# A change to a kernel

A Trainium2 kernel in raw Bass. Each change is traced through the code before it is run; then its result is given, and at the end why.

## The kernel

This version passes the check below. Parts that the changes do not touch are left out, as marked.

~~~python
import concourse.bass as bass
from concourse import mybir
from contextlib import ExitStack
F32 = mybir.dt.float32
BF16 = mybir.dt.bfloat16
I32 = mybir.dt.int32
FP8 = mybir.dt.float8e4
ALU = mybir.AluOpType
ACT = mybir.ActivationFunctionType
AX = mybir.AxisListType
P = 128
B, S, E = 8, 256, 512
NH, DH = 16, 32
HC = E // P
HPC = P // DH
NCH = S // P
# ... lines 17 to 27 left out
XB = NCH * E // MXB
# ... lines 29 to 35 left out
W_SLOPE = 2.0 ** 22 * 0.8125
W_BASE = 2.0 ** 23 * 0.5625 * W_UNIT
W_LOW = -6.0 * W_UNIT
W_HIGH = (2.0 ** 23 * 2.1875 + 6.0) * W_UNIT
INV_A = float((254 - 4) << 23)
ACT_MAX = 7.5 * 2.0 ** -6
W_OUT = 1.0 / (4.0 * W_UNIT)
A_OUT = 16.0
PW = 1024
# ... lines 45 to 51 stand in the diff
    def at(self, step, k):
        return step * self.per + k + 1
    def two_back(self, step, k):
        first = isinstance(step, int) and step == 0
        return self.at(step, max(k - 1, 0) if first else k - 1)
    def unit(self, w):
        return self.at(w, 1)
    def unit_before(self, w, n):
        return self.at(0, 0) if isinstance(w, int) and w < n else self.at(w, 1 - n)
class Chain:
    def __init__(self, eng, sem, per):
        self.eng, self.sem, self.per = eng, sem, per
        self.base = self.k = self.before = 0
    def link(self, ins):
        self.tag(ins)
        self.wait()
# ... lines 68 to 81 left out
def kernel_body(nc, x, ctx_in, wi, bi, wf, bf, ln_scale, w_gate, w_up, w_down,
                                              out):
    x_v = x.rearrange("b (c p) e -> b p c e", p=P)
# ... lines 85 to 92 left out
    with ExitStack() as st:
        def sb(name, shape, dt=F32):
            return st.enter_context(nc.sbuf_tensor(name, shape, dt))
        def sem(name):
            return st.enter_context(nc.semaphore(name))
        def stage(name, per=1):
            stages.append(Stage(sem(name), per))
            return stages[-1]
        x1_dram = nc.dram_tensor("x1_scratch", [TILES, P, E], F32, kind="Internal").ap()
# ... lines 102 to 109 left out
        lns = sb("lns", [P, E])
# ... lines 111 to 113 left out
        WuT = sb("WuT", [P, HC, INNER], BF16)
        WdT = sb("WdT", [P, IC, E], BF16)
        qTa = sb("qTa", [P, B, HC, S])
        kTa = sb("kTa", [P, B, HC, S])
        early = sb("early", [P, 4 * NCH * E])
        def early_part(i):
            return early[:, i * NCH * E:(i + 1) * NCH * E].rearrange("p (c e) -> p c e", c=NCH)
        xt = [early_part(p) for p in range(2)]
        ct = [early_part(2 + p) for p in range(2)]
# ... lines 123 to 129 stand in the diff
        rt1 = sb("rt1", [P, NCH])
        nm1 = sb("nm1", [P, NCH])
        nb1 = sb("nb1", [P, NCH])
        gT = sb("gT", [P, NCH + 1, P])
        movt = sb("movt", [P, HPC, HC * P], BF16)
        statt = sb("statt", [P, HPC, P], BF16)
        g5b = sb("g5b", [P, HC, P])
        ctc = sb("ctc", [P, E])
        qs = [sb(f"qs{p}", [P, HC, P]) for p in range(2)]
# ... lines 139 to 163 left out
        x8 = sb("x8", [P, NCH * E], FP8)
        xc = sb("xc", [P, NCH * E], BF16)
# ... lines 166 to 179 left out
        xqT = [spent_b[:, :, c * E:(c + 1) * E] for c in range(NCH)]
        sg = spent(0)
        pr = spent(1)
        x1r = [spent(2)[:, k * E:(k + 1) * E] for k in range(2)]
        yo = [spent(3)[:, k * E:(k + 1) * E] for k in range(2)]
        ya = [spent(4)[:, k * E:(k + 1) * E] for k in range(2)]
        pTs = [spent(5)[:, k * E:(k + 1) * E].bitcast(BF16) for k in range(2)]
        pc = [spent(6)[:, k * E:(k + 1) * E].bitcast(BF16) for k in range(2)]
        pd = [spent(7)[:, k * E:(k + 1) * E].bitcast(BF16) for k in range(2)]
        tail = [slice(k * E, (k + 1) * E) for k in range(2)]
# ... lines 190 to 215 left out
        tr_done = stage("tr_done", 2)
# ... lines 217 to 229 left out
        w_ld = [sem(f"w_ld{p}") for p in range(2)]
        y_ready = stage("y_ready")
        pow_ready = stage("pow_ready")
        m_ready = stage("m_ready")
        wn_ready = stage("wn_ready")
        wq_ready = stage("wq_ready")
        wT_mm = stage("wT_mm")
        wT_ev = stage("wT_ev")
# ... lines 238 to 244 stand in the diff
        qs_ready = stage("qs_ready")
        state_mm = stage("state_mm")
        state_ev = stage("state_ev")
        qk_done = stage("qk_done", 8)
        d_mm = stage("d_mm", 8)
        d_exp = stage("d_exp", 8)
        c_ready = stage("c_ready", 8)
        h_done = stage("h_done", 8)
        inter_done = stage("inter_done")
        h_ev = stage("h_ev", 2)
        sq_ready = stage("sq_ready")
        hv_ready = stage("hv_ready")
# ... lines 257 to 263 stand in the diff
        xn_ready = stage("xn_ready")
        xc_ready = stage("xc_ready")
        xq_ready = stage("xq_ready")
        xqT_mm = stage("xqT_mm")
        xqT_ev = stage("xqT_ev")
        gate_done = stage("gate_done", 2)
        up_done = stage("up_done", 2)
        silu_done = stage("silu_done", 2)
# ... lines 272 to 289 left out
        def spread(ap, n, width=MXB):
            return ap.unsqueeze(2).broadcast_to([P, n, width])
        def settle(eng):
            eng.sem_inc(waits_carried, 1)
        def pipeline(chain, eng, step):
            step(0, 0, 0, True, False)
            with eng.Fori(0, B // 2 - 1) as i:
                for q in range(2):
                    if chain and q == 0:
                        chain.enter(i)
                    step(2 * i + q + 1, 1 - q, i + q, False, False)
                if chain:
                    chain.again()
            if chain:
                chain.leave(B // 2 - 1)
            step(B - 1, 1, B // 2 - 1, False, True)
        def pipeline2(chain, eng, step):
            step(0, 0, 0, True, False)
            step(1, 1, 0, False, False)
            with eng.Fori(0, B // 2 - 2) as i:
                for q in range(2):
                    if chain and q == 0:
                        chain.enter(i)
                    step(2 * i + q + 2, q, i + 1, False, False)
                if chain:
                    chain.again()
            if chain:
                chain.leave(B // 2 - 2)
            step(B - 2, 0, B // 2 - 1, False, False)
            step(B - 1, 1, B // 2 - 1, False, True)
# ... lines 320 to 322 left out
        def _(sp):
# ... lines 324 to 328 left out
            def load_x(b, p):
                sp.dma_start(xt[p], x_v[b]).then_inc(x_ld[p], 16)
# ... lines 331 to 339 left out
            def pre_turn(b, p, n):
                sp.wait_ge(tr_done.sem, tr_done.at(b, 1))
                settle(sp)
                load_x(b + 2, p)
                sp.wait_ge(tr_done.sem, tr_done.at(b, 2))
                settle(sp)
                load_c(b + 2, p)
                sp.wait_ge(y_ready.sem, y_ready.unit(b))
                settle(sp)
                load_w(wd_v[b + 2], p, HC)
            with sp.Fori(0, B // 2 - 1) as i:
                for q in range(2):
                    pre_turn(2 * i + q, q, i)
            def load_gate(b):
                load_w(wg_v[b], 0, 2)
            def load_up(b):
# ... lines 356 to 363 stand in the diff
                    r = DROW * (2 * p + c)
                    t = slice(c * P, (c + 1) * P)
                    sp.dma_start(movt[r:r + SPLIT, :, :].rearrange("s j (i t) -> s (j i) t", t=P),
                                 gs_dram[0:SPLIT, rows, t]).then_inc(d_ld[p][c], 16)
                    for s in range(SPLIT):
                        k = r + SPLIT + HC * s
                        sp.dma_start(statt[k:k + HC, :, :],
                                     gs_dram[SPLIT + s, rows, t].rearrange("(j i) t -> i j t", i=HC)).then_inc(d_ld[p][c], 16)
            def load_carry(b):
                for j in range(HPC):
                    src = g5_dram[bass.ts(HPC * b + j, HC), :].rearrange("i t -> (i t)").unsqueeze(0)
                    sp.dma_start(g5b[DH * j:DH * (j + 1), :, :].rearrange("p i t -> p (i t)"),
                                 src.broadcast_to([DH, HC * P])).then_inc(g5b_ld, 16)
            sp.wait_ge(y_ready.sem, y_ready.unit(B - 2))
            load_gate(0)
            sp.wait_ge(y_ready.sem, y_ready.unit(B - 1))
            load_up(0)
            load_ctc(0)
            sp.wait_ge(y_ready.sem, y_ready.unit(B))
            load_gate(1)
            sp.wait_ge(split_ready, 1)
            sp.dma_start(gs_dram.rearrange("s p t -> p s t"), spl[:, :, :]).then_inc(gs_st, 16)
            sp.wait_ge(g5_ready, 1)
            sp.dma_start(g5_dram, g5).then_inc(g5_st, 16)
            sp.wait_ge(dve_init, 1)
            sp.wait_ge(tables_ready, 2)
            sp.wait_ge(gs_st, 16)
            sp.wait_ge(g5_st, 16)
            load_decay(0, 0)
# ... lines 393 to 402 stand in the diff
                if weights:
                    sp.wait_ge(y_ready.sem, y_ready.unit(2 * b + B + 2))
                    settle(sp)
                    load_gate(b + 2)
                sp.wait_ge(d_mm.sem, d_mm.at(b, 1))
                settle(sp)
                load_decay(b + 1, 1 - p)
                sp.wait_ge(qs_ready.sem, qs_ready.at(b, 1))
                settle(sp)
                load_carry(b + 1)
                sp.wait_ge(state_mm.sem, state_mm.at(b, 1))
                settle(sp)
                load_ctc(b + 1)
                if weights:
                    sp.wait_ge(y_ready.sem, y_ready.unit(2 * b + B + 3))
                    settle(sp)
# ... lines 419 to 425 stand in the diff
                    turn(2 * i + q + 1, 1 - q, False, True)
# ... lines 427 to 433 stand in the diff
                sp.dma_start(x1r[p], x1_dram[t]).then_inc(x1_ld[p], 16)
            load_x1(0, 0)
            load_x1(1, 1)
            store_x1(B - 1)
            sp.wait_ge(x1_st, 16 * B + 16)
            with sp.Fori(0, TILES // 2 - 1) as i:
                for p in range(2):
                    sp.wait_ge(y_out.sem, y_out.at(2 * i + p, 1))
                    settle(sp)
# ... lines 443 to 450 left out
        def _(gp):
# ... lines 452 to 458 left out
            ch = Chain(gp, pool_pre_step, 2 * POOL_PRE)
            def rsqrt(chain, dst, src, tmp, mean, negmean, bias):
                settle(gp)
                nc.gpsimd.tensor_scalar(negmean, mean, -1.0, 0.0, ALU.mult, ALU.add)
                chain.link(nc.gpsimd.tensor_scalar(tmp, src, 1.0, LN_EPS, ALU.mult, ALU.add))
                chain.link(nc.gpsimd.tensor_tensor(dst, tmp, mhalf[:, 0:NCH], ALU.pow))
                return nc.gpsimd.tensor_tensor(bias, negmean, dst, ALU.mult)
            def w_back(w, p):
                gp.wait_ge(wn_ready.sem, wn_ready.unit(w))
                settle(gp)
                nc.gpsimd.tensor_tensor(blocks(wq[p][:, :]), blocks(wq[p][:, :]), spread(ws4[p][:, :], UB),
                                        ALU.mult).then_inc(wq_ready.sem, 1)
# ... lines 471 to 475 left out
            def tables():
# ... lines 477 to 489 left out
                nc.gpsimd.tensor_tensor(cen[:, :], cen[:, :], ident[:, :], ALU.add).then_inc(pool_init, 1)
            def gate_weights():
                gp.wait_ge(const_ld, 16 * 5)
                nc.gpsimd.tensor_tensor(wgt[:, HC:2 * HC, :], wgt[:, HC:2 * HC, :], wgt[:, 2 * HC:3 * HC, :],
                                        ALU.add).then_inc(wgt_ready, 1)
            def pre_step(b, p, n, first, last):
                if not last:
                    x_rsqrt(b + 1)
                if first:
                    tables()
                    gate_weights()
                if not first:
                    w_back(b - 1, 1 - p)
            x_rsqrt(0)
            pipeline(ch, gp, pre_step)
            ch = Chain(gp, pool_step, 2 * POOL_LINKS)
            def head_rsqrt(b):
                var, guess, half, root = (sm[:, k] for k in (3, 4, 2, 0))
                gp.wait_ge(he_ready.sem, he_ready.at(b, 1))
                ch.link(nc.gpsimd.tensor_tensor(half, guess, guess, ALU.mult))
                ch.link(nc.gpsimd.tensor_tensor(half, half, var, ALU.mult))
                settle(gp)
                ch.link(nc.gpsimd.tensor_scalar(half, half, -0.5, 1.5, ALU.mult, ALU.add))
                nc.gpsimd.tensor_tensor(root, guess, half, ALU.mult).then_inc(hr_ready.sem, 1)
            def last_power(b, c):
                gp.wait_ge(hv_ready.sem, hv_ready.at(b, 1))
# ... lines 516 to 531 stand in the diff
                rsqrt(ch, rs2[:, :], mv2[:, :, 1], rt2[:, :], mv2[:, :, 0], nm2[:, :],
                      nb2[:, :]).then_inc(rs2_ready.sem, 1)
            def weigh(b, p):
                gp.wait_ge(gT_ev, 1)
                gp.wait_ge(vp_ready.sem, vp_ready.at(b, 1))
                gp.wait_ge(state_mm.sem, state_mm.at(b, 0))
                settle(gp)
                nc.gpsimd.tensor_tensor(vw[:, :, :].rearrange("p (i j) d -> p i j d", j=HPC),
                                        vp[p][:, 0, :, :].rearrange("p (i j) d -> p i j d", j=HPC),
                                        gT[:, NCH, bass.ts(b, NH)].rearrange("p (j i) -> p i j", i=HC).unsqueeze(3)
                                        .broadcast_to([P, HC, HPC, VW]), ALU.mult).then_inc(vw_ready.sem, 1)
            def carry_q(b, p):
                gp.wait_ge(g5b_ld, 16 * HPC * b + 16 * HPC)
                if not (isinstance(b, int) and b < 2):
                    gp.wait_ge(inter_done.sem, inter_done.at(b, -1))
                settle(gp)
                nc.gpsimd.tensor_tensor(qs[p][:, :, :], qTa[:, b, :, P:S], g5b[:, :, :], ALU.mult).then_inc(qs_ready.sem, 1)
            def back_x(b):
                gp.wait_ge(xc_ready.sem, xc_ready.at(b, 1))
                settle(gp)
# ... lines 552 to 576 stand in the diff
                settle(gp)
                nc.gpsimd.tensor_tensor(blocks(pd[h]), blocks(pc[h]),
                                        spread(ps4[h][:, :], PB), ALU.mult).then_inc(pq_ready.sem, 1)
            def add_x1(t, p, n):
                gp.wait_ge(x1_ld[p], 16 * n + 16)
                gp.wait_ge(out_st[p], 16 * n + 16)
                gp.wait_ge(y_ev.sem, y_ev.at(t, 1))
                settle(gp)
                nc.gpsimd.tensor_tensor(yo[p], x1r[p], ya[p], ALU.add).then_inc(y_out.sem, 1)
            back_p(0, 0)
            back_p(0, 1)
            last_power(B - 1, 0)
            back_p(1, 0)
            last_power(B - 1, 1)
            back_p(1, 1)
            add_x1(0, 0, 0)
# ... lines 593 to 599 stand in the diff
            back_x(B - 2)
            add_x1(2, 0, 1)
            for t in range(4, 8):
                back_p(t, 0)
                back_p(t, 1)
                if t == 4:
                    x1_rsqrt(B - 1)
                if t == 6:
                    back_x(B - 1)
# ... lines 609 to 621 left out
            settle(gp)
            nc.gpsimd.tensor_tensor(blocks(pd[1][:, tail[0]]), blocks(pc[1][:, tail[0]]),
                                    spread(ps4[1][:, tail_b[0]], PB // 2), ALU.mult).then_inc(tail_back[0], 1)
        @block.scalar
        def _(act):
# ... lines 627 to 630 left out
            act.dma_start(lns[:, :], ln_scale.rearrange("(a n) -> a n", a=1).broadcast_to([P, E])).then_inc(const_ld, 16)
# ... lines 632 to 638 left out
            def copy_T(b, k):
                act.wait_ge(tr_done.sem, tr_done.at(b, k + 1))
# ... lines 641 to 644 left out
            def round_const(w, p):
                act.wait_ge(pow_ready.sem, pow_ready.unit(w))
                nc.scalar.activation(wm[:, :], wm[:, :], ACT.Identity, scale=W_SLOPE,
                                     bias=wbase[:, 0:1]).then_inc(m_ready.sem, 1)
            def evac_gate_up(w, which, b):
                act.wait_ge(wT_mm.sem, wT_mm.unit(w))
                nc.scalar.activation((WgT, WuT)[which][:, :, bass.ts(b, 2 * P)],
                                     psC[1][:, :].bitcast(BF16).rearrange("p (c t) -> p c t", c=HC),
                                     ACT.Copy).then_inc(wT_ev.sem, 1)
            def evac_down(w, b):
                act.wait_ge(wT_mm.sem, wT_mm.unit(w))
                nc.scalar.activation(WdT[:, bass.ts(b, 2), :].rearrange("p a b -> p (a b)"), psC[1][:, :].bitcast(BF16),
                                     ACT.Copy).then_inc(wT_ev.sem, 1)
            def pre_step(b, p, n, first, last):
# ... lines 659 to 662 left out
                round_const(b, p)
                if not (first or last):
# ... lines 665 to 667 left out
            pipeline(None, act, pre_step)
# ... lines 669 to 683 left out
            gch.link(nc.scalar.activation(ab, ab, ACT.Exp, scale=-1.0))
            nc.scalar.activation(ab, ab, ACT.Ln, bias=ones[:, 0:1]).then_inc(ls_ready, 1)
            def copy_v(b, p, c):
                act.wait_ge(v_mm.sem, v_mm.at(b, c + 1))
                if c == 0:
                    act.wait_ge(h_done.sem, h_done.at(b - 1, 0) if not isinstance(b, int) or b else h_done.at(0, 0))
# ... lines 690 to 692 left out
            round_const(B, 0)
# ... lines 694 to 703 left out
            def head_power(b):
                act.wait_ge(hv_ready.sem, hv_ready.at(b, 1))
                ch.link(nc.scalar.activation(sm[:, 4], sm[:, 3], ACT.Ln))
                nc.scalar.activation(sm[:, 4], sm[:, 4], ACT.Exp, scale=-0.5).then_inc(he_ready.sem, 1)
            def copy_state(b, p):
                if not (isinstance(b, int) and b < 2):
# ... lines 710 to 716 left out
            def copy_h(b, p, c):
                if c == 0 and not (isinstance(b, int) and b < 2):
                    act.wait_ge(hn_ready.sem, hn_ready.at(b, -1))
                if c == 0:
                    act.wait_ge(h_done.sem, h_done.at(b, HPC))
                else:
                    act.wait_ge(inter_done.sem, inter_done.at(b, 1))
                nc.scalar.activation(hf[p][:, c, :, :].rearrange("p (i j) d -> p j i d", j=HPC),
                                     psA[:, :, :].rearrange("p j (i t) -> p j i t", i=HC)[:, :, :, 0:VW],
# ... lines 726 to 732 stand in the diff
                act.wait_ge(xc_ready.sem, xc_ready.at(b, 0))
                for c in range(NCH):
                    last = nc.scalar.activation(xn[:, c, :], x1[:, c, :], ACT.Identity, scale=rs2[:, c:c + 1],
                                                bias=nb2[:, c:c + 1])
                last.then_inc(xn_ready.sem, 1)
            def silu(t, h, first=False):
                act.wait_ge(p_ready.sem, p_ready.at(t, h))
                act.wait_ge(gate_done.sem, gate_done.at(t, h + 1))
                if first:
                    for a in range(PC):
                        last = nc.scalar.activation(sg[:, a * E:(a + 1) * E], psB[a][:, :], ACT.Silu, scale=W_OUT * A_OUT)
                    last.then_inc(silu_done.sem, 1)
                else:
                    nc.scalar.activation(sg, psA[:, 0:PC, :].rearrange("p a b -> p (a b)"), ACT.Silu,
                                         scale=W_OUT * A_OUT).then_inc(silu_done.sem, 1)
            def evac_xq(b):
# ... lines 749 to 785 stand in the diff
                exps(0, k)
            pipeline2(ch, act, step)
            def pT_copy(t, h):
                act.wait_ge(down_done.sem, down_done.two_back(t, h))
                act.wait_ge(pT_mm.sem, pT_mm.at(t, h + 1))
                nc.scalar.activation(pTs[h], psB[h][:, :].bitcast(BF16), ACT.Copy).then_inc(pT_ev.sem, 1)
            def y_copy(t, p):
                act.wait_ge(down_done.sem, down_done.at(t, 2))
# ... lines 794 to 796 left out
            def tile(t, p, moved=None, normed=None):
                for h in range(2):
                    pT_copy(t - 1, h)
                    silu(t, h)
                    if h == 0 and moved is not None:
                        evac_xq(moved)
                if normed is not None:
                    x1_norm(normed)
                y_copy(t - 1, p)
            x1_norm(B - 2)
# ... lines 807 to 822 left out
        def _(ve):
# ... lines 824 to 837 left out
            ch = Chain(ve, dve_pre_step, 2 * DVE_PRE)
# ... lines 839 to 842 left out
            def inverse(s4, inv, magic):
                return nc.vector.tensor_scalar(inv.bitcast(I32), s4.bitcast(I32), -1.0, magic, ALU.mult, ALU.add)
            def w_front(w, p, n):
                ve.wait_ge(w_ld[p], 16 * n + 16)
                ch.link(reduce_blocks(blocks(wraw[p][:, :]), wam[p][:, :]))
                ve.wait_ge(wq_ready.sem, wq_ready.unit_before(w, 2))
                ch.link(power(wam[p][:, :], ws4[p][:, :]))
                ch.link(inverse(ws4[p][:, :], winv[p][:, :], INV_W))
                nc.vector.tensor_tensor(blocks(wy[p][:, :]), blocks(wraw[p][:, :]), spread(winv[p][:, :], UB),
                                        ALU.mult).then_inc(y_ready.sem, 1)
            def w_pow(w, p):
                ve.wait_ge(y_ready.sem, y_ready.unit(w))
                ve.wait_ge(wn_ready.sem, wn_ready.unit_before(w, 1))
                nc.vector.tensor_scalar(wm[:, :].bitcast(I32), wy[p][:, :].bitcast(I32), EXPO, None,
                                        ALU.bitwise_and).then_inc(pow_ready.sem, 1)
            def w_round(w, p):
                ve.wait_ge(m_ready.sem, m_ready.unit(w))
                ch.link(nc.vector.scalar_tensor_tensor(out=wy[p][:, :], in0=wy[p][:, :], scalar=W_LOW, in1=wm[:, :],
                                                       op0=ALU.max, op1=ALU.add))
# ... lines 862 to 864 left out
            def x_stats(b, p, n):
# ... lines 866 to 872 left out
                settle(ve)
# ... lines 874 to 876 left out
            def pre_step(b, p, n, first, last):
                if first:
                    w_front(b, p, n)
                if not last:
                    x_stats(b + 1, *after(p, n))
                if not first:
                    w_front(b, p, n)
                    w_round(b - 1, 1 - p)
                w_pow(b, p)
            x_stats(0, 0, 0)
            pipeline(ch, ve, pre_step)
            ch = Chain(ve, dve_gate_step, 0)
            ch.k = 2
            w_front(B, 0, B // 2)
            w_round(B - 1, 1)
            w_pow(B, 0)
            w_front(B + 1, 1, B // 2)
            ve.wait_ge(hot_step, 2 * NCH * SPLIT)
            nc.vector.tensor_copy(movt[:, :, :].rearrange("p j (i t) -> p j i t", t=P),
                                  hot[:, :].unsqueeze(1).unsqueeze(3).broadcast_to([P, HPC, HC, P])).then_inc(tables_ready, 1)
            ve.wait_ge(ls_ready, 1)
            ch.link(nc.vector.scalar_tensor_tensor(out=f2[:, :], in0=mn[:, :], scalar=-1.0, in1=ab[:, :],
                                                   op0=ALU.mult, op1=ALU.subtract))
            ch.link(nc.vector.tensor_tensor_scan(fc, ones, f2, 0.0, ALU.mult, ALU.add))
            ch.link(nc.vector.tensor_tensor(ga, ig, fc, ALU.subtract))
            ch.link(nc.vector.tensor_tensor_scan(gmx, ga, ga, -3e38, ALU.max, ALU.max))
            nc.vector.tensor_scalar(spl[:, 0, :], gmx, -1.0, None, ALU.mult)
            ch.link(nc.vector.tensor_scalar(ng, gmx, -1.0, None, ALU.mult))
            nc.vector.tensor_tensor(nms, ng, fc, ALU.subtract).then_inc(decay_ready, 1)
            ch.tag(nc.vector.tensor_copy(spl[:, SPLIT, :], ga))
            ch.link(nc.vector.tensor_tensor(f2, ng, spl[:, 0, :], ALU.subtract))
            ch.tag(nc.vector.tensor_tensor(fc, ga, spl[:, SPLIT, :], ALU.subtract))
            ch.link(nc.vector.tensor_copy(spl[:, 1, :], f2))
# ... lines 910 to 915 left out
            w_pow(B + 1, 1)
            w_front(B + 2, 0, B // 2 + 1)
            w_round(B + 1, 1)
            ch = Chain(ve, dve_step, 2 * DVE_LINKS)
            def c_mult(b, n):
                ve.wait_ge(qk_done.sem, qk_done.at(b, n + 1))
                ve.wait_ge(d_exp.sem, d_exp.at(b, n + 1))
                nc.vector.scalar_tensor_tensor(out=DC[n % DCN][:, :], in0=psA[:, n % HPC, :], scalar=float(DH) ** -0.5,
                                               in1=DC[n % DCN][:, :], op0=ALU.mult, op1=ALU.mult).then_inc(c_ready.sem, 1)
            def head_var(b, p):
                n = hf[p][:, :, :, DH]
                ve.wait_ge(h_ev.sem, h_ev.at(b, 2))
                ch.tag(nc.vector.scalar_tensor_tensor(out=sm[:, 0], in0=n, scalar=-1.0, in1=n, op0=ALU.mult, op1=ALU.max))
# ... lines 929 to 931 left out
                ch.link(nc.vector.tensor_tensor(sm[:, 1].rearrange("p c (i j) -> p c i j", j=HPC),
                                                sm[:, 0].rearrange("p c (i j) -> p c i j", j=HPC), low, ALU.max))
                ch.link(nc.vector.tensor_scalar(sm[:, 1], sm[:, 1], EPS, D_MAX, ALU.add, ALU.min))
                nc.vector.scalar_tensor_tensor(out=sm[:, 0], in0=sm[:, 1], scalar=EPS, in1=sm[:, 1],
                                               op0=ALU.mult, op1=ALU.mult)
                ch.link(nc.vector.reduce_sum(sm[:, 2], sq, AX.X))
                nc.vector.scalar_tensor_tensor(out=sm[:, 3], in0=sm[:, 2], scalar=1.0 / DH, in1=sm[:, 0],
                                               op0=ALU.mult, op1=ALU.add).then_inc(hv_ready.sem, 1)
            def head_norm(b, p):
                ve.wait_ge(hr_ready.sem, hr_ready.at(b, 1))
                nc.vector.tensor_tensor(sq.rearrange("p c h d -> p (c h) d"),
                                        hf[p][:, :, :, 0:DH].rearrange("p c h d -> p (c h) d"),
# ... lines 944 to 950 stand in the diff
                settle(ve)
                for c in range(NCH):
                    last = nc.vector.bn_aggr(mv2[:, c, :], st2[:, c, :])
                last.then_inc(mv2_ready.sem, 1)
            def x1_amax(b, chain):
                ve.wait_ge(xn_ready.sem, xn_ready.at(b, 1))
                chain.link(reduce_blocks(blocks(xn.rearrange("p c e -> p (c e)")), xam[:, :]))
                ve.wait_ge(xq_ready.sem, xq_ready.at(b, 0))
                chain.link(power(xam[:, :], xs4[:, :]))
                chain.link(inverse(xs4[:, :], xinv[:, :], INV_A))
            def x1_scale(b, chain):
                settle(ve)
                chain.link(nc.vector.tensor_tensor(blocks(x8[:, :]), blocks(xn.rearrange("p c e -> p (c e)")),
                                                   spread(xinv[:, :], XB), ALU.mult, saturate=False))
            def x1_clamp(b):
                ve.wait_ge(xqT_mm.sem, xqT_mm.at(b, 0))
                settle(ve)
                nc.vector.tensor_scalar(xc[:, :], x8[:, :], ACT_MAX, -ACT_MAX, ALU.min,
                                        ALU.max).then_inc(xc_ready.sem, 1)
            def x1_round(b):
                x1_amax(b, ch)
# ... lines 972 to 1001 stand in the diff
                ve.wait_ge(silu_done.sem, silu_done.at(t, h + 1))
                ve.wait_ge(up_done.sem, up_done.at(t, h + 1))
                if first:
                    for a in range(PC):
                        last = nc.vector.tensor_tensor(pr[:, a * E:(a + 1) * E], sg[:, a * E:(a + 1) * E], psC[a][:, :],
                                                       ALU.mult)
                    last.then_inc(p_ready.sem, 1)
                else:
                    nc.vector.tensor_tensor(pr, sg, psA[:, PC:2 * PC, :].rearrange("p a b -> p (a b)"),
                                            ALU.mult).then_inc(p_ready.sem, 1)
                ve.wait_ge(p_ready.sem, p_ready.at(t, h + 1))
                fch.link(reduce_blocks(blocks(pr), pam[:, :]))
                ve.wait_ge(pq_ready.sem, pq_ready.two_back(t, h))
                fch.link(power(pam[:, :], ps4[h][:, :]))
                inverse(ps4[h][:, :], pinv[:, :], INV_A).then_inc(s4_ready.sem, 1)
                ve.wait_ge(s4_ready.sem, s4_ready.at(t, h + 1))
                settle(ve)
                fch.link(nc.vector.tensor_tensor(blocks(p8), blocks(pr), spread(pinv[:, :], PB), ALU.mult,
                                                 saturate=False))
                settle(ve)
                if last_one:
                    nc.vector.tensor_scalar(pc[h][:, tail[0]], p8[:, tail[0]], ACT_MAX, -ACT_MAX, ALU.min,
                                            ALU.max).then_inc(tail_q, 1)
                    fch.link(nc.vector.tensor_scalar(pc[h][:, tail[1]], p8[:, tail[1]], ACT_MAX, -ACT_MAX, ALU.min,
# ... lines 1026 to 1029 left out
            def tail_end(t):
                ve.wait_ge(pT_mm.sem, pT_mm.two_back(t, 1))
                settle(ve)
                nc.vector.tensor_tensor(blocks(pd[1][:, tail[1]]), blocks(pc[1][:, tail[1]]),
                                        spread(ps4[1][:, tail_b[1]], PB // 2), ALU.mult).then_inc(tail_back[1], 1)
# ... lines 1035 to 1040 left out
                nc.vector.scalar_tensor_tensor(out=yo[1], in0=psC[1][:, :], scalar=(W_OUT * A_OUT) ** 2, in1=x1r[1],
                                               op0=ALU.mult, op1=ALU.add).then_inc(y_out.sem, 1)
            pair(0, 0, first=True)
# ... lines 1044 to 1056 left out
            x1_stats(B - 1)
# ... lines 1058 to 1080 left out
        def _(pe):
            pe.wait_ge(pool_init, 3)
            gate_out = psC[0][:, :].rearrange("p (b c k) -> p b c k", b=B, c=NCH)
            def transpose_q(b, p, first):
                pe.wait_ge(qn_ready.sem, qn_ready.at(b, 1))
                if not first:
# ... lines 1087 to 1091 left out
                last.then_inc(tr_done.sem, 1)
            def transpose_k(b, p, n, first):
                pe.wait_ge(c_ld[p], 16 * n + 16)
                if not first:
# ... lines 1096 to 1100 left out
                last.then_inc(tr_done.sem, 1)
            def gate_bias():
# ... lines 1103 to 1105 left out
                nc.tensor.matmul(psC[0][:, :].rearrange("p (a k) -> p a k", k=GK), ones[0:1, 0:P],
                                 brow[0:1, :].unsqueeze(1).broadcast_to([1, B * NCH, GK]), start=True, stop=False,
                                 skip_group_check=True)
            def gates(b):
                pe.wait_ge(tr_ev.sem, tr_ev.at(b, 2))
                settle(pe)
# ... lines 1112 to 1117 left out
            def w_transpose(w, p, order):
                pe.wait_ge(wT_ev.sem, wT_ev.unit_before(w, 1))
                pe.wait_ge(wq_ready.sem, wq_ready.unit(w))
# ... lines 1121 to 1126 left out
            def pre_step(b, p, n, first, last):
                transpose_q(b, p, first)
                transpose_k(b, p, n, first)
                if first:
# ... lines 1131 to 1145 left out
            def centre(b, c):
# ... lines 1147 to 1150 left out
                settle(pe)
# ... lines 1152 to 1164 left out
            def qk(b, c):
                pe.wait_ge(h_ev.sem, h_ev.at(b, c))
                settle(pe)
# ... lines 1168 to 1174 left out
            def decay(b, p, n):
# ... lines 1176 to 1178 left out
                if not (isinstance(b, int) and b == 0 and n < 2):
                    pe.wait_ge(d_exp.sem, d_exp.at(b, n - 1))
                r = slice(DROW * (2 * p + c), DROW * (2 * p + c + 1))
                nc.tensor.matmul(psB[n % 2][:, :].rearrange("p (i t) -> p i t", i=HC), identb[:, :], mask[:, :].unsqueeze(1).broadcast_to([P, HC, P]),
# ... lines 1183 to 1207 left out
            def x_transpose(b):
                pe.wait_ge(xq_ready.sem, xq_ready.at(b, 1))
                dst = psC[1][:, :].bitcast(BF16)
                for k in range(NCH * HC):
                    last = nc.tensor.transpose(dst[:, k * P:(k + 1) * P], xd[:, k * P:(k + 1) * P], identb[:, :])
                last.then_inc(xqT_mm.sem, 1)
            def decay_qk(b, p):
                decay(b, p, 0)
                qk(b, 0)
                decay(b, p, 1)
            def step(b, p, n, first, last):
                for k in range(HPC):
                    heads(b, p, k)
                decay(b, p, 4)
                decay(b, p, 5)
# ... lines 1223 to 1231 stand in the diff
                for k in range(HPC, 2 * HPC):
                    heads(b, p, k)
                inter(b, p)
                if not last:
                    decay_qk(b + 1, 1 - p)
                    centre(b + 1, 0)
# ... lines 1238 to 1243 stand in the diff
            pe.wait_ge(pool_init, 4)
            centre(0, 0)
            pe.wait_ge(gexp_ready, 2)
            for k in range(NCH + 1):
                src = e2[:, k * P:(k + 1) * P] if k < NCH else wj[:, 0:P]
                last = nc.tensor.transpose(psB[1][:, k * P:(k + 1) * P], src, ident[:, :])
            last.then_inc(gT_mm, 1)
            qk(0, 0)
# ... lines 1252 to 1259 left out
            for b in range(B):
                step(b, b % 2, b // 2, b == 0, b == B - 1)
            def gate(t, b, q, h, free=False):
                if not free:
                    pe.wait_ge(silu_done.sem, silu_done.at(t, h))
                for a in range(PC):
                    for c in range(HC):
                        last = nc.tensor.matmul(psA[:, a, :], xqT[q][:, b, c * P:(c + 1) * P],
                                                WgT[:, c, h * PW + a * E:h * PW + (a + 1) * E],
                                                start=c == 0, stop=c == HC - 1)
                last.then_inc(gate_done.sem, 1)
            def first_half():
                pe.wait_ge(d_exp.sem, d_exp.at(B - 1, 8))
                for a in range(PC):
                    for c in range(HC):
                        last = nc.tensor.matmul(psB[a][:, :], xqT[0][:, 0, c * P:(c + 1) * P], WgT[:, c, a * E:(a + 1) * E],
                                                start=c == 0, stop=c == HC - 1)
# ... lines 1277 to 1282 stand in the diff
                                                start=c == 0, stop=c == HC - 1)
                last.then_inc(up_done.sem, 1)
            def up(t, b, q, h, free=False):
                if not free:
                    pe.wait_ge(p_ready.sem, p_ready.at(t, h))
                for a in range(PC):
                    for c in range(HC):
                        last = nc.tensor.matmul(psA[:, PC + a, :], xqT[q][:, b, c * P:(c + 1) * P],
                                                WuT[:, c, h * PW + a * E:h * PW + (a + 1) * E],
# ... lines 1292 to 1308 left out
            def tile(t, b, q, moved=None, second=False):
                for h in range(2):
                    if not (second and h == 0):
                        p_transpose(t - 1, h)
                    gate(t, b, q, h)
                    if second and h == 0:
                        p_transpose(t - 1, h)
                    up(t, b, q, h)
                    if h == 0 and moved is not None:
                        pe.wait_ge(y_ev.sem, y_ev.at(t - 2, 1))
                        x_transpose(moved)
# ... lines 1320 to 1324 left out
            tile(1, 0, 1, second=True)
            for t in range(2, 10):
                tile(t, t // 2, t % 2, moved={5: B - 2, 9: B - 1}.get(t))
            pe.wait_ge(xqT_ev.sem, xqT_ev.at(B - 1, 1))
# ... lines 1329 to 1367 left out
~~~

## The check

Each version is built for the chip and then run in the instruction-level simulator with its race detector on. The run must end, and the outputs must be finite and agree with the reference within bounds. A version can fail by a data race, a semaphore race, a deadlock, NaN or inf, wrong values, a read of memory that it has not written, or a refusal by the build. The simulator fills memory that was never written with NaN and refuses most reads of bytes that still belong to an earlier tile.

## Change 1, to the kernel above

~~~diff
--- before.py
+++ after.py
@@ -45,7 +45,7 @@
 PC = PW // E
 PK = PW // P
 PB = PW // MXB
-DVE_PRE, DVE_LINKS, FFN_LINKS, POOL_PRE, POOL_LINKS = 4, 17, 6, 2, 6
+DVE_PRE, DVE_LINKS, FFN_LINKS, POOL_PRE, POOL_LINKS = 4, 17, 6, 2, 5
 class Stage:
     def __init__(self, sem, per):
         self.sem, self.per = sem, per
@@ -123,7 +123,6 @@
         sq = early_part(0).rearrange("p c (h d) -> p c h d", d=DH)
         x1 = early_part(1)
         xn = early_part(2)
-        xr = early_part(3)
         stt = sb("stt", [P, NCH, 6])
         mv = sb("mv", [P, NCH, 2])
         rs1 = sb("rs1", [P, NCH])
@@ -238,7 +237,7 @@
         d_ld = [[sem(f"d_ld{p}{c}") for c in range(NCH)] for p in range(2)]
         g5b_ld = sem("g5b_ld")
         ctc_ld = sem("ctc_ld")
-        xr_ld = sem("xr_ld")
+        x_added = sem("x_added")
         v_mm = stage("v_mm", 2)
         vp_ready = stage("vp_ready", 2)
         vw_ready = stage("vw_ready")
@@ -257,7 +256,7 @@
         he_ready = stage("he_ready")
         hr_ready = stage("hr_ready")
         hn_ready = stage("hn_ready")
-        x1_ready = stage("x1_ready")
+        scaled = stage("scaled")
         x1_st = sem("x1_st")
         mv2_ready = stage("mv2_ready")
         rs2_ready = stage("rs2_ready")
@@ -356,8 +355,6 @@
                 load_w(wu_v[b], 1, 2)
             def load_ctc(b):
                 sp.dma_start(ctc[:, :], ctx_v[b][:, 0, :]).then_inc(ctc_ld, 16)
-            def load_xr(b):
-                sp.dma_start(xr, x_v[b]).then_inc(xr_ld, 16)
             def load_decay(b, p):
                 rows = bass.ts(b, NH)
                 for c in range(NCH):
@@ -393,10 +390,8 @@
             load_carry(0)
             sp.wait_ge(y_ready.sem, y_ready.unit(B + 1))
             load_up(1)
-            sp.wait_ge(tr_done.sem, tr_done.at(B - 1, 2))
-            load_xr(0)
             def store_x1(b):
-                sp.wait_ge(x1_ready.sem, x1_ready.at(b, 1))
+                sp.wait_ge(x_added, 16 * b + 16)
                 settle(sp)
                 sp.dma_start(x1_dram[bass.ts(b, NCH)].rearrange("c p e -> p c e"), x1).then_inc(x1_st, 16)
             def turn(b, p, first, weights):
@@ -419,7 +414,6 @@
                     load_up(b + 2)
                 if not first:
                     store_x1(b - 1)
-                    load_xr(b)
             turn(0, 0, True, True)
             with sp.Fori(0, B // 2 - 2) as i:
                 for q in range(2):
@@ -427,7 +421,6 @@
             turn(B - 3, 1, False, True)
             turn(B - 2, 0, False, False)
             store_x1(B - 2)
-            load_xr(B - 1)
             sp.wait_ge(x1_st, 16 * B)
             sp.wait_ge(inter_done.sem, inter_done.at(B - 1, 1))
             def load_x1(t, p):
@@ -516,16 +509,16 @@
                 last = nc.gpsimd.tensor_tensor(sm[:, 0, c, :], sm[:, 3, c, :], mhalf[:, 0:1].broadcast_to([P, NH]), ALU.pow)
                 if c == NCH - 1:
                     last.then_inc(hr_ready.sem, 1)
-            def layer_scale(b):
-                hn = sq.rearrange("p c h d -> p c (h d)")
+            def residual(b):
                 gp.wait_ge(hn_ready.sem, hn_ready.at(b, 1))
-                ch.link(nc.gpsimd.tensor_tensor(hn, hn, lns[:, :].unsqueeze(1).broadcast_to([P, NCH, E]), ALU.mult))
-            def residual(b):
-                gp.wait_ge(xr_ld, 16 * b + 16)
                 gp.wait_ge(x1_st, 16 * b + 16)
                 gp.wait_ge(xn_ready.sem, xn_ready.at(b, 0))
                 settle(gp)
-                nc.gpsimd.tensor_tensor(x1, sq.rearrange("p c h d -> p c (h d)"), xr, ALU.add).then_inc(x1_ready.sem, 1)
+                nc.gpsimd.tensor_tensor(x1, sq.rearrange("p c h d -> p c (h d)"),
+                                        lns[:, :].unsqueeze(1).broadcast_to([P, NCH, E]), ALU.mult).then_inc(scaled.sem, 1)
+                gp.wait_ge(scaled.sem, scaled.at(b, 1))
+                settle(gp)
+                gp.dma_start(x1, x_v[b], accum_op=ALU.add).then_inc(x_added, 16)
             def x1_rsqrt(b):
                 gp.wait_ge(mv2_ready.sem, mv2_ready.at(b, 1))
                 gp.wait_ge(xn_ready.sem, xn_ready.at(b, 0))
@@ -552,25 +545,25 @@
                 nc.gpsimd.tensor_tensor(blocks(xd[:, :]), blocks(xc[:, :]), spread(xs4[:, :], XB),
                                         ALU.mult).then_inc(xq_ready.sem, 1)
             def step(b, p, n, first, last):
+                second = isinstance(b, int) and b == 1
                 w_back(2 * b + B + 1, 1)
                 if not first:
                     head_rsqrt(b - 1)
-                    layer_scale(b - 1)
+                if not (first or second):
+                    back_x(b - 2)
+                if not first:
                     residual(b - 1)
                 if not last:
                     w_back(2 * b + B + 2, 0)
+                    carry_q(b + 1, 1 - p)
+                    weigh(b + 1, 1 - p)
                 if not first:
                     x1_rsqrt(b - 1)
-                if not last:
-                    carry_q(b + 1, 1 - p)
-                    weigh(b + 1, 1 - p)
-                if not (first or last):
-                    back_x(b - 1)
             w_back(B - 1, 1)
             w_back(B, 0)
             weigh(0, 0)
             carry_q(0, 0)
-            pipeline(ch, gp, step)
+            pipeline2(ch, gp, step)
             def back_p(t, h):
                 gp.wait_ge(q_ready.sem, q_ready.at(t, h + 1))
                 gp.wait_ge(pT_mm.sem, pT_mm.two_back(t, h))
@@ -593,7 +586,6 @@
             back_p(2, 0)
             back_p(2, 1)
             add_x1(1, 1, 0)
-            layer_scale(B - 1)
             back_p(3, 0)
             residual(B - 1)
             back_p(3, 1)
@@ -726,7 +718,7 @@
                                      ACT.Copy).then_inc(h_ev.sem, 1)
             def square(b, p):
                 act.wait_ge(h_ev.sem, h_ev.at(b, 2))
-                act.wait_ge(x1_ready.sem, x1_ready.at(b, 0))
+                act.wait_ge(scaled.sem, scaled.at(b, 0))
                 nc.scalar.activation(sq, hf[p][:, :, :, 0:DH], ACT.Square).then_inc(sq_ready.sem, 1)
             def x1_norm(b):
                 act.wait_ge(rs2_ready.sem, rs2_ready.at(b, 1))
@@ -749,37 +741,38 @@
                 act.wait_ge(xqT_mm.sem, xqT_mm.at(b, 1))
                 nc.scalar.activation(spent_b[:, b, 0:NCH * E], psC[1][:, :].bitcast(BF16), ACT.Copy).then_inc(xqT_ev.sem, 1)
             def step(b, p, n, first, last):
-                if not first:
-                    head_power(b - 1)
+                second = isinstance(b, int) and b == 1
+                if not (first or second):
+                    x1_norm(b - 2)
                 copy_h(b, p, 0)
                 exps(b, 4)
                 exps(b, 5)
+                if not first:
+                    head_power(b - 1)
                 if not last:
                     round_const(2 * b + B + 2, 0)
                 evac_gate_up(2 * b + B + 1, 1, b)
                 copy_v(b, p, 1)
-                if not first and not (isinstance(b, int) and b == 1):
-                    evac_xq(b - 2)
                 copy_state(b, p)
                 exps(b, 6)
                 exps(b, 7)
                 if last:
                     act.preload_act_table_set("silu_and_others")
-                else:
-                    round_const(2 * b + B + 3, 1)
                 copy_h(b, p, 1)
                 if last:
                     silu(0, 0, first=True)
                 else:
                     exps(b + 1, 0)
                     exps(b + 1, 1)
-                    if not first:
-                        x1_norm(b - 1)
+                    round_const(2 * b + B + 3, 1)
                     copy_v(b + 1, 1 - p, 0)
                     exps(b + 1, 2)
                     exps(b + 1, 3)
+                square(b, p)
+                if not (first or second):
+                    evac_xq(b - 2)
+                if not last:
                     evac_gate_up(2 * b + B + 2, 0, b + 1)
-                square(b, p)
             round_const(B + 1, 1)
             evac_gate_up(B, 0, 0)
             for k in range(HPC):
@@ -944,7 +937,7 @@
                                         spread(sm[:, 0].rearrange("p c h -> p (c h)"), NCH * NH),
                                         ALU.mult).then_inc(hn_ready.sem, 1)
             def x1_stats(b):
-                ve.wait_ge(x1_ready.sem, x1_ready.at(b, 1))
+                ve.wait_ge(x_added, 16 * b + 16)
                 for c in range(NCH):
                     last = nc.vector.bn_stats(st2[:, c, :], x1[:, c, :])
                 ch.link(last)
@@ -972,30 +965,31 @@
                 x1_scale(b, ch)
                 x1_clamp(b)
             def step(b, p, n, first, last):
+                second = isinstance(b, int) and b == 1
                 more = not (isinstance(b, int) and b >= B - 2)
                 for k in range(HPC):
                     c_mult(b, k)
+                if not last:
+                    w_pow(2 * b + B + 2, 0)
                 if not first:
                     head_var(b - 1, 1 - p)
-                if not last:
-                    w_pow(2 * b + B + 2, 0)
-                    w_front(2 * b + B + 3, 1, b + B // 2 + 1)
+                if not (first or second):
+                    x1_round(b - 2)
                 if not first:
                     head_norm(b - 1, 1 - p)
                 if not last:
                     w_round(2 * b + B + 2, 0)
                 for k in range(HPC, 2 * HPC):
                     c_mult(b, k)
-                if not first:
-                    x1_stats(b - 1)
                 if not last:
+                    w_front(2 * b + B + 3, 1, b + B // 2 + 1)
                     w_pow(2 * b + B + 3, 1)
                 if more:
                     w_front(2 * b + B + 4, 0, b + B // 2 + 2)
                 if not last:
                     w_round(2 * b + B + 3, 1)
-                if not (first or last):
-                    x1_round(b - 1)
+                if not first:
+                    x1_stats(b - 1)
             pipeline2(ch, ve, step)
             fch = Chain(ve, dve_ffn_step, 2 * FFN_LINKS)
             def pair(t, h, first=False, last_one=False):
@@ -1223,9 +1217,6 @@
                 w_transpose(2 * b + B + 1, 1, rows_order)
                 centre(b, 1)
                 qk(b, 1)
-                if b >= 2:
-                    pe.wait_ge(wT_ev.sem, wT_ev.unit(2 * b + B + 1))
-                    x_transpose(b - 2)
                 state(b)
                 decay(b, p, 6)
                 decay(b, p, 7)
@@ -1238,6 +1229,8 @@
                     decay(b + 1, 1 - p, 2)
                     decay(b + 1, 1 - p, 3)
                 if b >= 2:
+                    pe.wait_ge(wT_ev.sem, wT_ev.unit(2 * b + B + 1))
+                    x_transpose(b - 2)
                     pe.wait_ge(xqT_ev.sem, xqT_ev.at(b - 2, 1))
                 if not last:
                     w_transpose(2 * b + B + 2, 0, rows_order)
@@ -1277,6 +1270,7 @@
                 last.then_inc(gate_done.sem, 1)
                 pe.wait_ge(state_ev.sem, state_ev.at(B - 1, 1))
                 pe.wait_ge(wT_ev.sem, wT_ev.unit(3 * B - 1))
+                pe.wait_ge(xqT_ev.sem, xqT_ev.at(B - 3, 1))
                 for a in range(PC):
                     for c in range(HC):
                         last = nc.tensor.matmul(psC[a][:, :], xqT[0][:, 0, c * P:(c + 1) * P], WuT[:, c, a * E:(a + 1) * E],
~~~

### Trace

1. The diff, in order.
- `POOL_LINKS` 6 to 5.
- `xr = early_part(3)` is dropped.
- Semaphore `xr_ld` becomes `x_added`. Stage `x1_ready` becomes `scaled`.
- SP: `load_xr` and its four uses go, one of them with the wait on `tr_done.at(B - 1, 2)`. `store_x1` waits for `x_added`.
- Pool: `layer_scale` merges into `residual`, which writes x1 = sq * lns and then adds x by `gp.dma_start(x1, x_v[b], accum_op=ALU.add)`. The step is reordered, `back_x` lags by 2, and `pipeline2` replaces `pipeline`. The tail loses `layer_scale(B - 1)`.
- ACT: `square` waits for `scaled`. `x1_norm` lags by 2 and goes first. `head_power`, `round_const(2b+B+3)`, `square` and `evac_xq` move.
- DVE: `x1_stats` waits for `x_added`. `x1_round` lags by 2. `w_front(2b+B+3)` and `x1_stats` move later.
- PE: `x_transpose(b - 2)` (psC[1]) moves below the decays of b+1. `first_half` gains a wait on `xqT_ev.at(B - 3, 1)`.

2. Link count. `head_rsqrt` has three `ch.link`, `rsqrt` has two, and the removed `layer_scale` had one. 6 becomes 5, and `w_back`, `carry_q` and `weigh` show none. The loop of `pipeline2` runs i = 0, 1 over steps 2 to 5, each with five links, so 2 * 5 per trip agrees with the constant. The body of `Chain` is left out. On DVE the loop steps 2 to 5 each keep the same set of calls, so 17 stands.

3. Is the accumulating DMA legal and ordered? It is issued from Pool. The Trainium skill's DMA page ties accumulate to SWDGE, so this is the right engine, and both sides are float32 data in the kernel's use. The page also warns that an accumulate beside another access of the same bytes loses writes. The write before it is the multiply: `.then_inc(scaled.sem, 1)`, then `gp.wait_ge(scaled.sem, scaled.at(b, 1))`. Readers afterwards are `bn_stats` and `store_x1`, both behind `x_added >= 16b+16`. For b = 0 that is 16, one whole DMA. A second one cannot be in flight, because `residual(b)` waits for `x1_st >= 16b+16`, and the store of b-1 itself waits for the previous `x_added`. This closes.

4. Is x1 overwritten while read? `residual(b-1)` waits for `xn_ready.at(b-1, 0)`, so `x1_norm(b-2)` has finished. That norm follows `rs2_ready`, hence `mv2_ready`, hence the statistics. The store is covered by `x1_st`. No reader is left open.

5. sq: `square(b)` waits for `scaled.at(b, 0)`, the multiply of b-1, the last reader of sq; the DMA does not touch sq. lns is constant. `xr` has no remaining printed user.

6. A middle step, b = 3, for cycles.
- ACT: `x1_norm(1)` needs `rs2_ready(1)`, from Pool step 2, which needs `x1_stats(1)` at the end of DVE step 2. Then `copy_h(3,0)`, exps 4 and 5, and `head_power(2)`, which needs `head_var(2)` in DVE after c_mult 0 to 3.
- DVE: `x1_round(1)` needs `xn_ready(1)`, already issued, and the transpose of b = 0 from PE step 2. `head_norm(2)` needs `head_rsqrt(2)`, which Pool issues before `back_x(1)`.
- Pool: `back_x(1)`, `residual(2)`, `w_back(16)`, then `weigh(4)`, which needs `copy_v(4,0)`. That follows `round_const(17)`, fed by `w_pow(17)`, which on Pool needs only `w_back(15)`.
- DVE `w_front(18)` needs `w_back(16)`, which lies before `weigh`.
No cycle here.

7. PE and ACT at b = 3. PE: heads, `inter`, decays of b = 4, the wait on wT_ev of unit 15, `x_transpose(1)`, the wait `xqT_ev.at(1, 1)`, then `w_transpose(16)`. ACT: `copy_h(3,1)`, exps(4,0) and (4,1), `round_const(17)`, `copy_v(4,0)`, exps(4,2) and (4,3), `square(3)`, `evac_xq(1)`, `evac_gate_up(16)`. All four decays of b = 4 precede the transpose on PE, and all four exps precede `evac_xq` on ACT. The PSUM use is also ordered: psC[1] is evacuated of unit 15 before the transpose, and of the transpose before unit 16. The middle trips run.

8. First trips. Step 0 has none of the lagged work. Step 1 has `second` true, so `x1_norm`, `x1_round`, `back_x` and `evac_xq` are all skipped, and PE's `if b >= 2` agrees. At step 2 all of them handle batch 0. `carry_q(2)` is now called with an integer but still waits, since 2 is not below 2.

9. Last step, b = 7, with `last` true. PE runs `step` from `for b in range(B)`, so the block `if b >= 2:` is entered:
`x_transpose(b - 2)` is `x_transpose(5)`, then `pe.wait_ge(xqT_ev.sem, xqT_ev.at(b - 2, 1))`. With per = 1 the value is 5 + 1 + 1 = 7. By the numbering of `at`, where `at(0, 0)` is 1 before any work, that needs `evac_xq(0)` to `evac_xq(5)`.
Is `evac_xq(5)` reached on ACT? `evac_xq(b - 2)` with b = 7 is in ACT's own last step, but now after
`if last: silu(0, 0, first=True)` and `square(b, p)`.

10. What does that silu wait for? `act.wait_ge(gate_done.sem, gate_done.at(t, h + 1))` with t = h = 0 gives 0 * 2 + 1 + 1 = 2, one gate result beyond the starting value. The printed increments of `gate_done` are in `gate` and `first_half`. Both are defined after PE's loop of `step` calls, so on PE's in-order stream their matmuls lie after the wait of step 9.
So PE waits for `evac_xq(5)`, which stands behind `silu(0, 0)`, which waits for PE's first gate matmuls, which stand behind PE's wait.

11. Could another line break this cycle? The start value of the stages is left out, but `gate_done.at(0, 0)` is 1 and `silu` uses the same numbering for the first real result. The passing code had `evac_xq(b - 2)` right after `copy_v(b, p, 1)`, ahead of the silu, so its PE wait was met. The added `xqT_ev.at(B - 3, 1)` wait in `first_half`, placed after the gate matmuls, would have suited the new ACT order. The same wait in `step`, earlier, is not limited by `if not last`. The cycle stands on every schedule.

12. Remaining places. Tail `x1_norm(B - 2)` and `back_x(B - 2)` continue the lag: step 7 handles batch 5, the tail starts at 6. `residual(B - 1)` waits for `xn_ready` of batch 6, issued by ACT's tail. SP's `store_x1(6)` needs `x_added` of 112, from Pool step 7, which needs nothing behind the silu. No race is found ahead of the stop.

13. Weighing. The new accumulating DMA is ordered on both sides and the counts agree. The one fault is certain: at step 7 PE holds at `xqT_ev >= 7` while ACT holds at `gate_done >= 2`. The forecast is a deadlock, met before any gate matmul is issued.

Verdict before the run: it deadlocks (chance of passing: 3 in 100).

### Result

The version deadlocked.

~~~text
DeadlockException: Deadlock detected!
simulate(): machine quiescent with 7 timeline(s) still parked — deadlock:
  Core 0: ACT waits for PE, PE waits for ACT.
  The program has branches, so an instruction said to be still to come may never run.
  Core 0: ACT is stuck at I-1851 (Activation, kernel.py:735): gate_done (Sem180) is 1 and must be >= 2. PE I-5329 (Matmult, kernel.py:1268) would add 1, but comes 8 instructions after I-5321, where PE is stuck; 23 more instructions would add to it.
  Core 0: PE is stuck at I-5321 (EventSemaphore, just before kernel.py:1268): xqT_ev (Sem179) is 6 and must be >= 7. ACT I-1857 (Activation, kernel.py:742) would add 1, but comes 4 instructions after I-1851, where ACT is stuck; 2 more instructions would add to it.
  Core 0: PL is stuck at I-1074 (EventSemaphore, just before kernel.py:571): q_ready (Sem185) is 1 and must be >= 2. DVE I-2986 (TensorScalarPtr, kernel.py:1022) would add 1, but comes 10 instructions after I-2971, where DVE is stuck; 22 more instructions would add to it.
  Core 0: DVE is stuck at I-2971 (EventSemaphore, just before kernel.py:1000): silu_done (Sem182) is 1 and must be >= 2. ACT I-1852 (Activation, kernel.py:735) would add 1, but comes 1 instruction after I-1851, where ACT is stuck; 23 more instructions would add to it.
  Core 0: SP is stuck at I-540 (EventSemaphore, just before kernel.py:396): x_added (Sem152) is 112 and must be >= 128. PL I-1121 (DMACopy, kernel.py:521) would add 16, but comes 26 instructions after I-1074, where PL is stuck.
~~~

## Trying a fix

Steps 9 and 10 found this fault. PE stands at `xqT_ev` 6, needing 7 from `evac_xq(5)`; ACT stands before it in `silu(0, 0, first=True)` at `gate_done` 1, needing 2 from `first_half`. The final step must let PE reach those gate matmuls, as the added `first_half` wait already provides for psC.

~~~diff
--- before.py
+++ after.py
@@ -1232,5 +1232,6 @@
                     pe.wait_ge(wT_ev.sem, wT_ev.unit(2 * b + B + 1))
                     x_transpose(b - 2)
-                    pe.wait_ge(xqT_ev.sem, xqT_ev.at(b - 2, 1))
+                    if not last:
+                        pe.wait_ge(xqT_ev.sem, xqT_ev.at(b - 2, 1))
                 if not last:
                     w_transpose(2 * b + B + 2, 0, rows_order)
~~~

In step 7 PE now goes on to the gate matmuls, which write `psB` and read batch 0, so `silu(0, 0)`, `square(7)` and `evac_xq(5)` can follow. `first_half` waits for that evacuation before writing `psC`, and the last step has no `w_transpose` to reuse `psC[1]`. `x_added` at 112 shows batch 6 already scaled, so `square(7)` is free. The risk is a hidden fault in the left-out tail, which never ran. Chance of passing: 88 in 100.

The patched version passed the check.

The run confirms that PE's last-step wait closed the cycle and that the tail completes; a chip did not run it. The patch cures the fault, adds no order and gives up nothing: before `psC` is rewritten, `first_half` still waits for `xqT_ev.at(B - 3, 1)`. "the last step has no `w_transpose` to reuse `psC[1]`" holds only after the transpose: `w_transpose(2 * b + B + 1, 1, rows_order)` runs before it.

## Why change 1 failed

The rule comes from the code: two in-order engines never advance when the increment that each awaits lies behind the other's wait. Before the change, `evac_xq(b - 2)` stood after `copy_v(b, p, 1)`, ahead of the silu, and that protected PE's wait. A chip would hang too (not run): the Trainium skill, "Debugging Trainium Hangs", lists an unsatisfiable set of semaphore waits as a usual cause.

The trace in hindsight. The forecast of a deadlock was right. Steps 9 and 10 decided it, and the patched version bears them out.

Step 1, "`load_xr` and its four uses", is false: three calls are removed, `load_xr(0)`, `load_xr(b)` and `load_xr(B - 1)`. Step 3, "Readers afterwards are `bn_stats` and `store_x1`", is false: `x1_norm` reads `x1[:, c, :]` as well, ordered through `mv2_ready` and `rs2_ready`.

Step 6, "which on Pool needs only `w_back(15)`", is false: `w_pow(17)` stands behind `head_norm(2)` on DVE, so it also needs `head_rsqrt(2)`, which Pool issues after `w_back(15)`; both lie before `weigh(4)`, so the step's result holds. The dtype of `x`, on which step 3's "float32 data" rests, is not printed. The start value left open in step 11 is settled: `gate_done` stands at 1 with no gate matmul issued. Step 12's 112 for `x_added` is confirmed.

To carry over. When work on one engine is delayed within a software-pipelined step, recheck the peeled last step on its own: its extra early work, here the first silu, may wait for another engine that is itself waiting for the delayed work.
